# A change to a kernel

A Trainium2 kernel in Tile for eight cores. Each change is traced through the code before it is run; then its result is given, and at the end why.

## The inputs

From the reference program:

~~~python
kernel_name = 'mk_xattn_ffn_d1_seqx_r4_37f202'
~~~

The reference program's inputs, by name, type and shape, before any split over the cores:

~~~text
x: bfloat16 [8, 112, 256]
ctx_1024: bfloat16 [8, 375, 256]
L0_ffn_gate_w: bfloat16 [256, 8]
L0_ffn_w1: bfloat16 [8, 256, 1024]
L0_ffn_b1: bfloat16 [8, 1024]
L0_ffn_w2: bfloat16 [8, 1024, 256]
L0_ffn_b2: bfloat16 [8, 256]
~~~

## The kernel

This version passes the check below.

~~~python
from concourse import mybir
from concourse.replica_groups import CoreAddress, get_dma_mask_from_physical, logical_to_physical_core_id
F32 = mybir.dt.float32
F16 = mybir.dt.float16
BF = mybir.dt.bfloat16
U32 = mybir.dt.uint32
I32 = mybir.dt.int32
ACTF = mybir.ActivationFunctionType
OP = mybir.AluOpType
AX = mybir.AxisListType
T, D, V, E, FF = 112, 256, 375, 8, 1024
NB, JB = 3, 16
CAP = NB * JB
NB2 = 4
MW = 2 * NB * JB + 2
VP, VJ = 125, 3
G = E + 1
EPS = 1e-5
NARM = 512
ALL8 = ("core_a", "core_b", "hbm")
def input_shard_spec():
    return {
        "x": (ALL8, None, None),
        "ctx_1024": (ALL8, None, None),
        "L0_ffn_w1": (ALL8, None, None),
        "L0_ffn_b1": (ALL8, None),
        "L0_ffn_w2": (ALL8, None, None),
        "L0_ffn_b2": (ALL8, None),
    }
def peer_masks(chip, node):
    phys = [logical_to_physical_core_id(8 * chip + r, node) for r in range(8)]
    return [get_dma_mask_from_physical(phys[r], phys[0]) for r in range(1, 8)]
def kernel(tc, ins, outs):
    nc = tc.nc
    x_in, ctx_in = ins["x"], ins["ctx_1024"]
    gw_in = ins["L0_ffn_gate_w"]
    w1_in, b1_in, w2_in, b2_in = (ins["L0_ffn_" + n] for n in ("w1", "b1", "w2", "b2"))
    out = outs[0]
    pe, dve, act, pool = nc.tensor, nc.vector, nc.scalar, nc.gpsimd
    with (
        tc.sbuf_pool(name="sb", bufs=1) as sb,
        tc.psum_pool(name="psH", bufs=3) as psH,
        tc.psum_pool(name="psY", bufs=3) as psY,
        tc.psum_pool(name="psC", bufs=1) as psC,
    ):
        recv = sb.tile([128, E, MW], BF, name="recv")
        recv_t = recv[:, :, :2 * CAP].rearrange("p r (k i j) -> p r k i j", k=2, i=NB)
        recv2 = sb.tile([128, E, 2, NB2, JB], BF, name="recv2")
        yr2 = sb.tile([128, NB2, D], BF, name="yrb")
        every2 = sb.tile([T, E, D], BF, name="every2")
        yr = [sb.tile([128, D], BF, name=f"yr{i}") for i in range(NB)]
        near = sb.tile([T, 3, D], BF, name="near")
        far = sb.tile([T, 4, D], BF, name="far")
        shared = [recv[:], *[t[:] for t in yr], near[:], far[:], recv2[:], yr2[:], every2[:]]
        def dummies(n, ps=psY, cols=512):
            d_ps = ps.tile([128, 512], F32, name="d_ps", tag="y" if ps is psY else "h")
            for _ in range(n):
                pe.matmul(d_ps[:, :cols], lhsT=zeros[:, :128], rhs=zeros[:, :cols], start=True, stop=True)
        with (
            tc.collective(replica_groups=[list(range(8))], shared_outs=shared, sems=NB + 6) as cc,
            tc.manual_schedule(),
        ):
            x_sb = sb.tile([T, D], BF, name="x_sb")
            nc.sync.dma_start(out=x_sb[:], in_=x_in[0])
            ctx = sb.tile([VP, VJ, D], BF, name="ctx")
            nc.scalar.dma_start(out=ctx[:], in_=ctx_in[0].rearrange("(p j) d -> p j d", j=VJ))
            gw = sb.tile([128, 2, E], BF, name="gw")
            nc.sync.dma_start(out=gw[:], in_=gw_in[:, :].rearrange("(k p) e -> p k e", p=128))
            b1r = sb.tile([8, 128], BF, name="b1r")
            nc.sync.dma_start(out=b1r[:], in_=b1_in[0].rearrange("(c p) -> c p", p=128))
            b2r = sb.tile([1, D], BF, name="b2r")
            nc.sync.dma_start(out=b2r[:], in_=b2_in[:, :])
            w1 = sb.tile([128, 2, FF], BF, name="w1")
            nc.sync.dma_start(out=w1[:], in_=w1_in[0].rearrange("(k p) f -> p k f", p=128))
            w2 = sb.tile([128, 8, D], BF, name="w2")
            nc.sync.dma_start(out=w2[:], in_=w2_in[0].rearrange("(c p) d -> p c d", p=128))
            act.preload_act_table_set("natural_log_exp_and_others")
            zeros = sb.tile([128, 512], BF, name="zeros")
            dve.memset(zeros[:], 0.0)
            avg = sb.tile([128, 128], BF, name="avg")
            dve.memset(avg[:], 1.0 / D)
            ident = sb.tile([128, 128], BF, name="ident")
            pool.memset(ident[:], 1.0)
            pool.affine_select(out=ident[:], in_=ident[:], compare_op=OP.is_equal, fill=0.0,
                               base=0, pattern=[[-1, 128]], channel_multiplier=1)
            identh = sb.tile([128, 128], F16, name="identh")
            dve.tensor_copy(out=identh[:], in_=ident[:])
            mhalf = sb.tile([T, 1], F32, name="mhalf")
            dve.memset(mhalf[:], -0.5)
            ones_h = sb.tile([1, 128], F16, name="ones_h")
            dve.memset(ones_h[:], 1.0)
            ones_t = sb.tile([T, 128], F16, name="ones_t")
            dve.memset(ones_t[:], 1.0)
            ones_b = sb.tile([1, 128], BF, name="ones_b")
            dve.memset(ones_b[:], 1.0)
            gg = sb.tile([128, 2, 2, G], F16, name="gg")
            dve.memset(gg[:, :, 0, E:G], 1.0 / D)
            dve.memset(gg[:, :, 1, E:G], 0.0)
            utri = sb.tile([T, T], F16, name="utri")
            pool.memset(utri[:], 1.0)
            pool.affine_select(out=utri[:], in_=utri[:], compare_op=OP.is_ge, fill=0.0,
                               base=0, pattern=[[1, T]], channel_multiplier=-1)
            iota_e = sb.tile([T, E], U32, name="iota_e")
            pool.iota(iota_e[:], pattern=[[1, E]], base=0, channel_multiplier=0)
            base_e = sb.tile([1, E], F16, name="base_e")
            pool.iota(base_e[:], pattern=[[128, E]], base=0, channel_multiplier=0,
                      allow_small_or_imprecise_dtypes=True)
            dummies(6)
            st1 = sb.tile([T, 6], F32, name="st1")
            dve.bn_stats(out=st1[:], in_=x_sb[:])
            mv1 = sb.tile([T, 2], F32, name="mv1")
            dve.bn_aggr(out=mv1[:], in_=st1[:])
            xch = sb.tile([T, D], F16, name="xch")
            dve.tensor_scalar(out=xch[:], in0=x_sb[:], scalar1=mv1[:, 0:1], scalar2=None, op0=OP.subtract)
            xcl = sb.tile([T, D], F16, name="xcl")
            dve.scalar_tensor_tensor(out=xcl[:], in0=x_sb[:], scalar=mv1[:, 0:1], in1=xch[:],
                                     op0=OP.subtract, op1=OP.subtract)
            nmx1 = sb.tile([T, 1], F32, name="nmx1")
            rs1 = sb.tile([T, 1], F32, name="rs1")
            pool.tensor_scalar(out=rs1[:], in0=mv1[:, 1:2], scalar1=EPS, scalar2=None, op0=OP.add)
            pool.tensor_tensor(out=rs1[:], in0=rs1[:], in1=mhalf[:], op=OP.pow)
            nrs1 = sb.tile([T, 1], F32, name="nrs1")
            pool.tensor_scalar(out=nrs1[:], in0=rs1[:], scalar1=-1.0, scalar2=None, op0=OP.mult)
            pool.tensor_scalar(out=nmx1[:], in0=mv1[:, 0:1], scalar1=-1.0, scalar2=None, op0=OP.mult)
            iota_s = sb.tile([T, NB, E, JB], F16, name="iota_s")
            pool.iota(iota_s[:], pattern=[[JB, NB], [128, E], [1, JB]], base=1, channel_multiplier=0,
                      allow_small_or_imprecise_dtypes=True)
            ctxT = sb.tile([128, 2, VJ, VP], BF, name="ctxT")
            cps = [psH.tile([128, VJ, 128], BF, name="c_ps", tag="h") for _ in range(2)]
            xh_ps = psC.tile([128, 2, T], F16, name="xh_ps", tag="c0")
            for k in range(2):
                for j in range(VJ):
                    pe.transpose(cps[k][:, j, :VP], ctx[:, j, k * 128:(k + 1) * 128], ident[:VP, :VP])
                if k == 0:
                    for kk in range(2):
                        pe.transpose(xh_ps[:, kk, :], xch[:, kk * 128:(kk + 1) * 128], identh[:T, :T])
            gm_ps = psY.tile([128, E], F32, name="gm_ps", tag="y")
            for k in range(2):
                pe.matmul(gm_ps[:], lhsT=avg[:], rhs=gw[:, k, :], start=(k == 0), stop=(k == 1))
            xl_ps = psC.tile([128, 2, T], F16, name="xl_ps", tag="c1")
            for k in range(2):
                pe.transpose(xl_ps[:, k, :], xcl[:, k * 128:(k + 1) * 128], identh[:T, :T])
            dve.tensor_copy(out=ctxT[:, 0, :, :], in_=cps[0][:, :, :VP])
            act.copy(out=ctxT[:, 1, :, :], in_=cps[1][:, :, :VP])
            xhT = sb.tile([128, 2, T], F16, name="xhT")
            dve.tensor_copy(out=xhT[:], in_=xh_ps[:])
            xlT = sb.tile([128, 2, T], F16, name="xlT")
            act.copy(out=xlT[:], in_=xl_ps[:])
            s_ps = psH.tile([T, VJ, VP], F32, name="s_ps", tag="h")
            for n, (lhs, k) in enumerate(((xhT, 0), (xhT, 1), (xlT, 0), (xlT, 1))):
                pe.matmul(s_ps[:], lhsT=lhs[:, k, :], rhs=ctxT[:, k, :, :], start=(n == 0), stop=(n == 3))
            gc = sb.tile([128, 2, E], F32, name="gc")
            dve.tensor_tensor(out=gc[:], in0=gw[:], in1=gm_ps[:, None, :].broadcast_to([128, 2, E]), op=OP.subtract)
            dve.tensor_copy(out=gg[:, :, 0, :E], in_=gc[:])
            dve.tensor_tensor(out=gg[:, :, 1, :E], in0=gc[:], in1=gg[:, :, 0, :E], op=OP.subtract)
            cg_ps = psY.tile([VP, VJ, 2, G], F32, name="cg_ps", tag="y")
            for j in range(VJ):
                for k in range(2):
                    pe.matmul(cg_ps[:, j, :, :], lhsT=ctxT[:, k, j, :], rhs=gg[:, k, :, :], start=(k == 0), stop=(k == 1))
            xg_ps = psY.tile([T, 2, G], F32, name="xg_ps", tag="y")
            for k in range(2):
                pe.matmul(xg_ps[:], lhsT=xhT[:, k, :], rhs=gg[:, k, :, :], start=(k == 0), stop=False)
            for k in range(2):
                pe.matmul(xg_ps[:, 0, :], lhsT=xlT[:, k, :], rhs=gg[:, k, 0, :], start=False, stop=(k == 1))
            dummies(3, psH)
            nmx = sb.tile([T, 1], F32, name="nmx")
            junk = sb.tile([T, VJ, VP], BF, name="junk")
            dve.tensor_scalar(out=junk[:], in0=s_ps[:], scalar1=nrs1[:], scalar2=3.0e38,
                              op0=OP.mult, op1=OP.min, accum_out=nmx[:])
            prob = sb.tile([T, VJ, VP], F16, name="prob")
            ssum = sb.tile([T, 1], F32, name="ssum")
            act.activation(out=prob[:], in_=s_ps[:], func=ACTF.Exp, bias=nmx[:], scale=rs1[:], accum_out=ssum[:])
            cg = sb.tile([VP, VJ, G], F32, name="cg")
            dve.tensor_reduce(out=cg[:], in_=cg_ps[:].rearrange("p j h g -> p j g h"), op=OP.add, axis=AX.X)
            cgh = sb.tile([VP, VJ, G], F16, name="cgh")
            dve.tensor_copy(out=cgh[:], in_=cg[:])
            cgl = sb.tile([VP, VJ, G], F16, name="cgl")
            dve.tensor_tensor(out=cgl[:], in0=cg[:], in1=cgh[:], op=OP.subtract)
            xl = sb.tile([T, G], F32, name="xl")
            dve.tensor_reduce(out=xl[:], in_=xg_ps[:].rearrange("p h g -> p g h"), op=OP.add, axis=AX.X)
            pT_ps = psC.tile([VP, VJ, T], F16, name="pT_ps", tag="c0")
            for j in range(VJ):
                pe.transpose(pT_ps[:, j, :], prob[:, j, :], identh[:T, :T])
            rsum = sb.tile([T, 1], F32, name="rsum")
            dve.reciprocal(out=rsum[:], in_=ssum[:])
            dgh = sb.tile([T, T], F16, name="dgh")
            dve.tensor_scalar(out=dgh[:], in0=identh[:T, :T], scalar1=ssum[:], scalar2=None, op0=OP.mult)
            pT = sb.tile([VP, VJ, T], F16, name="pT")
            dve.tensor_copy(out=pT[:], in_=pT_ps[:])
            lp_ps = psC.tile([T, G], F32, name="lp_ps", tag="c1")
            for n, (g, j) in enumerate([(g, j) for g in (cgh, cgl) for j in range(VJ)]):
                pe.matmul(lp_ps[:], lhsT=pT[:, j, :], rhs=g[:, j, :], start=(n == 0), stop=(n == 5))
            u_ps = psY.tile([T, D], F32, name="u_ps", tag="y")
            pe.matmul(u_ps[:], lhsT=dgh[:], rhs=x_sb[:], start=True, stop=False)
            for j in range(VJ):
                pe.matmul(u_ps[:], lhsT=pT[:, j, :], rhs=ctx[:, j, :], start=False, stop=(j == VJ - 1))
            lg = sb.tile([T, G], F32, name="lg")
            dve.scalar_tensor_tensor(out=lg[:], in0=lp_ps[:], scalar=rsum[:], in1=xl[:], op0=OP.mult, op1=OP.add)
            mx8 = sb.tile([T, 8], F32, name="mx8")
            dve.max(out=mx8[:], in_=lg[:, :E])
            d2 = sb.tile([T, 1], F32, name="d2")
            dve.tensor_scalar(out=d2[:], in0=lg[:, E:G], scalar1=lg[:, E:G], scalar2=-1.0, op0=OP.mult, op1=OP.mult)
            ix8 = sb.tile([T, 8], U32, name="ix8")
            dve.max_index(out=ix8[:], in_max=mx8[:], in_values=lg[:, :E])
            nd2 = sb.tile([T, 1], F32, name="nd2")
            dve.tensor_scalar(out=nd2[:], in0=d2[:], scalar1=EPS, scalar2=None, op0=OP.add)
            oneh = sb.tile([T, E], F16, name="oneh")
            dve.tensor_tensor(out=oneh[:], in0=iota_e[:], in1=ix8[:, 0:1].broadcast_to([T, E]), op=OP.is_equal)
            m2 = sb.tile([T, 1], F32, name="m2")
            dve.tensor_tensor(out=m2[:], in0=lg[:, E:G], in1=mv1[:, 0:1], op=OP.add)
            pos_ps = psC.tile([T, E], F32, name="pos_ps", tag="c0")
            pe.matmul(pos_ps[:], lhsT=ones_h[:, :T], rhs=base_e[:], start=True, stop=False)
            pe.matmul(pos_ps[:], lhsT=utri[:], rhs=oneh[:], start=False, stop=True)
            cnt_ps = psC.tile([128, E], F32, name="cnt_ps", tag="c1")
            pe.matmul(cnt_ps[:], lhsT=ones_t[:], rhs=oneh[:], start=True, stop=True)
            sq = sb.tile([T, D], F32, name="sq")
            vs2 = sb.tile([T, 1], F32, name="vs2")
            act.activation(out=sq[:], in_=u_ps[:], func=ACTF.Square, bias=nmx1[:], scale=rsum[:], accum_out=vs2[:])
            lnv = sb.tile([T, 1], F32, name="lnv")
            act.activation(out=lnv[:], in_=vs2[:], func=ACTF.Ln, bias=nd2[:], scale=1.0 / D)
            rs2 = sb.tile([T, 1], F32, name="rs2")
            act.activation(out=rs2[:], in_=lnv[:], func=ACTF.Exp, scale=-0.5)
            x2 = sb.tile([T, D], F32, name="x2")
            act.activation(out=x2[:], in_=u_ps[:], func=ACTF.Copy, scale=rsum[:])
            junk8 = sb.tile([T, E], F32, name="junk8")
            slot = sb.tile([T, 1], F32, name="slot")
            dve.tensor_tensor_reduce(out=junk8[:], in0=pos_ps[:], in1=oneh[:], scale=1.0, scalar=0.0,
                                     op0=OP.mult, op1=OP.add, accum_out=slot[:])
            xc2 = sb.tile([T, D], F16, name="xc2")
            dve.tensor_scalar(out=xc2[:], in0=u_ps[:], scalar1=rsum[:], scalar2=m2[:], op0=OP.mult, op1=OP.subtract)
            P = sb.tile([T, NB, E, JB], F16, name="P")
            dve.tensor_scalar(out=P[:], in0=iota_s[:], scalar1=slot[:], scalar2=rs2[:], op0=OP.is_equal, op1=OP.mult)
            msg = sb.tile([128, E, MW], BF, name="msg")
            msg_t = msg[:, :, :2 * CAP].rearrange("p r (k i j) -> p r k i j", k=2, i=NB)
            cnt8 = sb.tile([128, E], F32, name="cnt8")
            dve.max(out=cnt8[:], in_=cnt_ps[:])
            dve.tensor_copy(out=msg[:, :, 2 * CAP:], in_=cnt8[:, None, 0:1].broadcast_to([128, E, 2]))
            dummies(3, psH)
            for k in range(2):
                g_ps = psH.tile([128, NB, E, JB], F32, name="g_ps", tag="h")
                pe.matmul(g_ps[:], lhsT=xc2[:, k * 128:(k + 1) * 128], rhs=P[:], start=True, stop=True)
                dst = msg_t[:, :, k, :, :].rearrange("p e i j -> p i e j")
                if k == 0:
                    dve.tensor_copy(out=dst, in_=g_ps[:])
                else:
                    act.copy(out=dst, in_=g_ps[:])
            cc.remote_dma_broadcast_einops(recv[:], msg[:], remote_sem=cc.sems[0], rearrange="R p S f -> S p R f")
            cc.wait_inc(cc.sems[0], 16, acquire=[recv[:]])
            nb = sb.tile([T, 1], F32, name="nb")
            dve.tensor_scalar(out=nb[:], in0=mx8[:, 0:1], scalar1=rs2[:], scalar2=-1.0, op0=OP.mult, op1=OP.mult)
            wsum = sb.tile([T, 1], F32, name="wsum")
            act.activation(out=junk8[:], in_=lg[:, :E], func=ACTF.Exp, bias=nb[:], scale=rs2[:], accum_out=wsum[:])
            b1T_ps = psC.tile([128, 8], BF, name="b1T_ps", tag="c1")
            pe.transpose(b1T_ps[:], b1r[:], ident[:8, :8])
            b1T = sb.tile([128, 8], F32, name="b1T")
            dve.tensor_copy(out=b1T[:], in_=b1T_ps[:])
            wt = sb.tile([T, 1], F32, name="wt")
            dve.tensor_tensor(out=wsum[:], in0=wsum[:], in1=rs2[:], op=OP.mult)
            dve.reciprocal(out=wt[:], in_=wsum[:])
            act.preload_act_table(ACTF.Gelu)
            y_ps = [psY.tile([128, D], F32, name=f"y_ps{i}", tag="y") for i in range(NB)]
            for i in range(NB):
                pe.matmul(y_ps[i][:], lhsT=ones_b[:], rhs=b2r[:], start=True, stop=False)
            PT = sb.tile([128, NB, T], F16, name="PT")
            pt_ps = psC.tile([128, NB, T], F16, name="pt_ps", tag="c0")
            for i in range(NB):
                pe.transpose(pt_ps[:, i, :], P[:, i, :, :], identh[:T, :T])
            dve.tensor_copy(out=PT[:], in_=pt_ps[:])
            most = sb.tile([1, E], F32, name="most")
            dve.tensor_copy(out=most[:], in_=recv[0:1, :, 2 * CAP])
            dve.max(out=most[:], in_=most[:])
            most_i = sb.tile([1, 1], I32, name="most_i")
            dve.tensor_copy(out=most_i[:], in_=most[:, 0:1])
            hT = [sb.tile([128, NB, 128], BF, name=f"hT{c}") for c in range(8)]
            def up(c):
                h_ps = psH.tile([128, NB, E, JB], F32, name="h_ps", tag="h")
                for k in range(2):
                    pe.matmul(h_ps[:], lhsT=w1[:, k, c * 128:(c + 1) * 128],
                              rhs=recv_t[:, :, k, :, :].rearrange("p r i j -> p i r j"),
                              start=(k == 0), stop=(k == 1))
                act.activation(out=hT[c][:], in_=h_ps[:].rearrange("p i r j -> p i (r j)"),
                               func=ACTF.Gelu, bias=b1T[:, c:c + 1], scale=1.0)
            def down(c, blocks):
                for i in blocks:
                    pe.matmul(y_ps[i][:], lhsT=hT[c][:, i, :], rhs=w2[:, c, :], start=False, stop=(c == 7))
            for c in range(8):
                up(c)
                if c >= 2:
                    down(c - 2, range(NB - 1))
            for i in range(NB - 1):
                down(6, [i])
                down(7, [i])
            for c in range(8):
                down(c, [NB - 1])
            yb = [sb.tile([128, D], BF, name=f"yb{i}") for i in range(NB)]
            o_ps = psC.tile([T, D], F32, name="o_ps", tag="c1")
            for i in range(NB):
                dve.tensor_copy(out=yb[i][:], in_=y_ps[i][:])
                cc.remote_dma_broadcast_einops(yr[i][:], yb[i][:], remote_sem=cc.sems[1 + i],
                                               rearrange="R (S a) f -> S (R a) f")
                cc.wait_inc(cc.sems[1 + i], 16, acquire=[yr[i][:]])
            for i in range(NB):
                pe.matmul(o_ps[:], lhsT=PT[:, i, :], rhs=yr[i][:], start=(i == 0), stop=(i == NB - 1))
            res = sb.tile([T, D], BF, name="res")
            dve.scalar_tensor_tensor(out=res[:], in0=o_ps[:], scalar=wt[:], in1=x2[:], op0=OP.mult, op1=OP.add)
            masks = [bin(m).count("1") for m in peer_masks(0, 0)]
            for arm in tc.SwitchCoreId([mybir.EngineType.Pool, mybir.EngineType.SP], n=NARM):
                rank = arm.logical % 8
                if rank == 0:
                    nc.sync.dma_start(out=out[0], in_=res[:])
                    cc.wait_inc(cc.sems[NB + 1], sum(masks[:3]), acquire=[near[:]])
                    nc.sync.dma_start(out=out[1:4, :, :].rearrange("r p f -> p r f"), in_=near[:])
                    cc.wait_inc(cc.sems[NB + 2], sum(masks[3:]), acquire=[far[:]])
                    nc.sync.dma_start(out=out[4:, :, :].rearrange("r p f -> p r f"), in_=far[:])
                else:
                    phys = logical_to_physical_core_id(arm.logical - rank, arm.node_id_4)
                    to = CoreAddress.from_physical(phys)
                    dst = near[:, rank - 1, :] if rank < 4 else far[:, rank - 4, :]
                    cc.remote_dma(dst, res[:], remote_sem=cc.sems[NB + 1 + rank // 4], pid=to.pnc,
                                  routing_id=to.rid, dma_engine_mask=get_dma_mask_from_physical(arm.pa.phys, phys))
            over = nc.values_load(most_i[0:1, 0:1])
            with tc.If(over > CAP):
                base = sb.tile([T, D], F32, name="base")
                dve.scalar_tensor_tensor(out=base[:], in0=o_ps[:], scalar=wt[:], in1=x2[:], op0=OP.mult, op1=OP.add)
                iota2 = sb.tile([T, NB2, E, JB], F16, name="iota2")
                pool.iota(iota2[:], pattern=[[JB, NB2], [128, E], [1, JB]], base=CAP + 1, channel_multiplier=0,
                          allow_small_or_imprecise_dtypes=True)
                P2 = sb.tile([T, NB2, E, JB], F16, name="P2")
                dve.tensor_scalar(out=P2[:], in0=iota2[:], scalar1=slot[:], scalar2=rs2[:],
                                  op0=OP.is_equal, op1=OP.mult)
                msg2 = sb.tile([128, E, 2, NB2, JB], BF, name="msg2")
                for k in range(2):
                    g_ps = psH.tile([128, NB2, E, JB], F32, name="g2_ps", tag="h")
                    pe.matmul(g_ps[:], lhsT=xc2[:, k * 128:(k + 1) * 128], rhs=P2[:], start=True, stop=True)
                    dve.tensor_copy(out=msg2[:, :, k, :, :].rearrange("p e i j -> p i e j"), in_=g_ps[:])
                cc.remote_dma_broadcast_einops(recv2[:].rearrange("p r k i j -> p r (k i j)"),
                                               msg2[:].rearrange("p s k i j -> p s (k i j)"),
                                               remote_sem=cc.sems[NB + 3], rearrange="R p S f -> S p R f")
                cc.wait_inc(cc.sems[NB + 3], 16, acquire=[recv2[:]])
                PT2 = sb.tile([128, NB2, T], F16, name="PT2")
                pt_ps = psC.tile([128, NB2, T], F16, name="pt2_ps", tag="c0")
                for i in range(NB2):
                    pe.transpose(pt_ps[:, i, :], P2[:, i, :, :], identh[:T, :T])
                dve.tensor_copy(out=PT2[:], in_=pt_ps[:])
                y2_ps = [psY.tile([128, 2, D], F32, name=f"y2_ps{i}", tag="y") for i in range(2)]
                hT2 = [sb.tile([128, NB2, 128], BF, name=f"hTb{c}") for c in range(8)]
                for c in range(8):
                    h_ps = psH.tile([128, NB2, E, JB], F32, name="h2_ps", tag="h")
                    for k in range(2):
                        pe.matmul(h_ps[:], lhsT=w1[:, k, c * 128:(c + 1) * 128],
                                  rhs=recv2[:, :, k, :, :].rearrange("p r i j -> p i r j"),
                                  start=(k == 0), stop=(k == 1))
                    act.activation(out=hT2[c][:], in_=h_ps[:].rearrange("p i r j -> p i (r j)"),
                                   func=ACTF.Gelu, bias=b1T[:, c:c + 1], scale=1.0)
                for i in range(NB2):
                    pe.matmul(y2_ps[i // 2][:, i % 2, :], lhsT=ones_b[:], rhs=b2r[:], start=True, stop=False)
                    for c in range(8):
                        pe.matmul(y2_ps[i // 2][:, i % 2, :], lhsT=hT2[c][:, i, :], rhs=w2[:, c, :],
                                  start=False, stop=(c == 7))
                yb2 = sb.tile([128, NB2, D], BF, name="yb2")
                for i in range(2):
                    dve.tensor_copy(out=yb2[:, 2 * i:2 * i + 2, :], in_=y2_ps[i][:])
                cc.remote_dma_broadcast_einops(yr2[:].rearrange("p i d -> p (i d)"),
                                               yb2[:].rearrange("p i d -> p (i d)"), remote_sem=cc.sems[NB + 4],
                                               rearrange="R (S a) f -> S (R a) f")
                cc.wait_inc(cc.sems[NB + 4], 16, acquire=[yr2[:]])
                o2_ps = psY.tile([T, D], F32, name="o2_ps", tag="y")
                for i in range(NB2):
                    pe.matmul(o2_ps[:], lhsT=PT2[:, i, :], rhs=yr2[:, i, :], start=(i == 0), stop=(i == NB2 - 1))
                res2 = sb.tile([T, D], BF, name="res2")
                dve.scalar_tensor_tensor(out=res2[:], in0=o2_ps[:], scalar=wt[:], in1=base[:],
                                         op0=OP.mult, op1=OP.add)
                cc.remote_dma_broadcast_einops(every2[:], res2[:], remote_sem=cc.sems[NB + 5],
                                               repeat="R p f -> S p R f")
                cc.wait_inc(cc.sems[NB + 5], 16, acquire=[every2[:]])
                nc.sync.dma_start(out=out[:, :, :].rearrange("r p f -> p r f"), in_=every2[:])
~~~

## The check

Each version is built for the chip and then run in the instruction-level simulator with its race detector on. The run must end, and the outputs must be finite and agree with the reference within bounds. A version can fail by a data race, a semaphore race, a deadlock, NaN or inf, wrong values, a read of memory that it has not written, or a refusal by the build. The simulator fills memory that was never written with NaN and refuses most reads of bytes that still belong to an earlier tile. Tile gives a tile its slot at its first write; tiles of one tag take their slots in the order in which the code first writes them, while other ready work may be reordered; a deadlock over slots is found when the kernel is built. The race detector takes semaphore waits and drains, with what follows from them, as order. Queue order serves between TensorE's matmuls and transposes, except in the row-tile case below; on another engine it does not order a compute instruction's write after an earlier compute instruction's read, whatever the distance. It also counts as data races, when nothing orders them, two engines on one PSUM bank and 32-partition quadrant, reads included; two matmuls from different row tiles of one tiling mode into one bank and quadrant; and two Pool instructions in which different Q7 cores both read or both write the same 16 partitions, the cores being counted from each operand's start partition. A wait on an engine's compute instruction covers its earlier compute instructions. Most reads of SBUF or PSUM bytes last written under another tensor's name are refused, padding included.

## Change 1, to the kernel above

~~~diff
--- before.py
+++ after.py
@@ -220,8 +220,6 @@
             act.activation(out=lnv[:], in_=vs2[:], func=ACTF.Ln, bias=nd2[:], scale=1.0 / D)
             rs2 = sb.tile([T, 1], F32, name="rs2")
             act.activation(out=rs2[:], in_=lnv[:], func=ACTF.Exp, scale=-0.5)
-            x2 = sb.tile([T, D], F32, name="x2")
-            act.activation(out=x2[:], in_=u_ps[:], func=ACTF.Copy, scale=rsum[:])
             junk8 = sb.tile([T, E], F32, name="junk8")
             slot = sb.tile([T, 1], F32, name="slot")
             dve.tensor_tensor_reduce(out=junk8[:], in0=pos_ps[:], in1=oneh[:], scale=1.0, scalar=0.0,
@@ -235,7 +233,7 @@
             cnt8 = sb.tile([128, E], F32, name="cnt8")
             dve.max(out=cnt8[:], in_=cnt_ps[:])
             dve.tensor_copy(out=msg[:, :, 2 * CAP:], in_=cnt8[:, None, 0:1].broadcast_to([128, E, 2]))
-            dummies(3, psH)
+            dummies(4, psH)
             for k in range(2):
                 g_ps = psH.tile([128, NB, E, JB], F32, name="g_ps", tag="h")
                 pe.matmul(g_ps[:], lhsT=xc2[:, k * 128:(k + 1) * 128], rhs=P[:], start=True, stop=True)
@@ -266,6 +264,9 @@
             for i in range(NB):
                 pe.transpose(pt_ps[:, i, :], P[:, i, :, :], identh[:T, :T])
             dve.tensor_copy(out=PT[:], in_=pt_ps[:])
+            dummies(3, psH)
+            x2 = sb.tile([T, D], F32, name="x2")
+            dve.tensor_scalar(out=x2[:], in0=u_ps[:], scalar1=rsum[:], scalar2=None, op0=OP.mult)
             most = sb.tile([1, E], F32, name="most")
             dve.tensor_copy(out=most[:], in_=recv[0:1, :, 2 * CAP])
             dve.max(out=most[:], in_=most[:])
@@ -287,10 +288,11 @@
                 up(c)
                 if c >= 2:
                     down(c - 2, range(NB - 1))
-            for i in range(NB - 1):
-                down(6, [i])
-                down(7, [i])
-            for c in range(8):
+            down(6, range(NB - 1))
+            down(0, [NB - 1])
+            down(1, [NB - 1])
+            down(7, range(NB - 1))
+            for c in range(2, 8):
                 down(c, [NB - 1])
             yb = [sb.tile([128, D], BF, name=f"yb{i}") for i in range(NB)]
             o_ps = psC.tile([T, D], F32, name="o_ps", tag="c1")
~~~

### Trace

1. The diff, in order.
 - The ACT `x2` copy of `u_ps` is removed (SBUF `x2`, one bank of tag "y").
 - `dummies(3, psH)` becomes `dummies(4, psH)` (tag "h").
 - After the `PT` copy come `dummies(3, psH)` and `x2` as a DVE `tensor_scalar` from `u_ps` with `rsum`.
 - The tail of `down` is reordered (`y_ps[0..2]`, `hT`, `w2`).

2. Removed ACT `x2`. Its readers are `res` and, in the If, `base`. Both stand after the new write, under the same name, and the tile is still `[T, D]` F32. The ACT neighbours `rs2` and `junk8` do not read `x2`. The act wrote `Copy(rsum * u)`; the DVE writes `u * rsum` in fp32, the same value.

3. `dummies(4, psH)`. One `d_ps` takes one "h" slot, and the loop runs four matmuls of 512 fp32 columns, one whole 2 KiB bank, each with `start=True, stop=True`. `zeros` is `[128, 512]` and written by the early memset. Nothing reads `d_ps`, so its slot frees after the last write. The next tiles are two `g_ps` on three slots, which closes.

4. The added `dummies(3, psH)`. One more "h" tile comes between the second `g_ps` and the first `h_ps`. The `g_ps` readers, `dve.tensor_copy(out=dst...)` and `act.copy`, do not depend on any later "h" tile. Rotation goes d, g, g, d, h0, h1: each new one waits only for an older evacuation. No circle here.

5. Operands of the new `x2`. Input `u_ps` is a PSUM fp32 `[112, 256]`, the only tensor input; `rsum` is a `[T, 1]` F32 pointer scalar; the output is SBUF. The Trainium skill's PSUM page lets VectorE read any dtype and take one PSUM tensor input. `rsum` is written once by `reciprocal`. ACT `sq` also reads this bank; it is the same tensor, and Tile serializes two engines on one bank within a tensor, as for `xc2`.

6. Does the later read of `u_ps` collide with the slots of "y"? There are three slots. Writers in order: early `d_ps`, `gm_ps`, `cg_ps`, `xg_ps`, `u_ps`, `y_ps0`, `y_ps1`, `y_ps2`. With rotation: 0, 1, 2, 0, 1, 2, 0, 1. So `y_ps2` falls on the bank of `u_ps`; with a free pool the count is the same, since `u_ps`, `y_ps0` and `y_ps1` fill three slots. The write `pe.matmul(y_ps[i][:], lhsT=ones_b[:], rhs=b2r[:], start=True, stop=False)` for i=2 must follow the new `x2`, though it is written above it.

7. Is that a circle? `x2` needs `u_ps` and `rsum`, neither of which needs `y_ps2`. In strictly written order DVE would put `x2` behind `PT`, `PT` needs the `pt_ps` transposes, and those stand behind the `y_ps2` matmul on PE: a circle. Data dependencies alone give none: `pt_ps` is in psC "c0", needing `pos_ps` read by the slot reduction, and `P`. Under the stated slot rule only first writes of one tag keep their order, while ready work may pass. Transposes, `PT`, the "h" dummies and `x2` may run ahead of the blocked `y_ps2` matmul; then `u_ps` is released. What `tc.manual_schedule()` does to that freedom is not printed, so a residual risk stays.

8. If `y_ps2` waits, who else waits? First `up(0)` needs `recv`, `w1` and "h"; `down(0, range(2))` uses only `y_ps0` and `y_ps1`. Nothing that `x2` needs depends on these.

9. The `down` tail by hand. In the loop c=2 runs down(0), c=5 down(3), c=7 down(5), for blocks 0 and 1. Then down(6) for both, block 2 with c=0 and c=1, down(7) for both with stop, and block 2 with c=2..7. Each block gets c=0..7 once, `stop` last at c=7; the three groups lie in separate banks, each started by its own bias matmul. `hT[0]` and `hT[1]` are written by the first two Gelus. All are full 128-row PE work.

10. Semaphores, remote copies and the If are unchanged in counts. `yb[i]` reads `y_ps[i]` after its c=7 matmul by tracked dependence. `base` reads `x2`, which was written unconditionally.

11. Weighing. The riskiest access is the late read of `u_ps` against the first write of `y_ps2`; the release of `u_ps` after `x2` closes it as a race. The only failure in sight is a slot deadlock, should the written order be kept strictly on each queue. The printed dependencies contain no circle, so a pass is the forecast, with deadlock as the clear alternative.

Verdict before the run: it passes the check (chance of passing: 52 in 100).

### Result

The version deadlocked.

~~~text
concourse.bass_interp.DeadlockException: Deadlock detected!
Tile y_ps2_335 (needed by I-338, InstMatmult from kernel.py::261) is waiting for a slot of tag 'y' of pool 'psY' (bufs=3); all of that tag's slots are held by u_ps_266, y_ps0_333, y_ps1_334.
If the tiles on a line above must be live at the same time, raise bufs= for their tag or give some of them another tag.
Core 0, ins I-341, InstMatmult from kernel.py::265 deadlocked waiting for instruction I-338, InstMatmult from kernel.py::261 to start in instruction I-341
Core 0, ins I-342, InstMatmult from kernel.py::265 deadlocked waiting for instruction I-341, InstMatmult from kernel.py::265 to start in instruction I-342
Core 0, ins I-343, InstMatmult from kernel.py::265 deadlocked waiting for instruction I-342, InstMatmult from kernel.py::265 to start in instruction I-343
Core 0, ins I-344, InstTensorCopy from kernel.py::266 deadlocked waiting for instruction I-342, InstMatmult from kernel.py::265 to complete in instruction I-344
Core 0, ins I-344, InstTensorCopy from kernel.py::266 deadlocked waiting for instruction I-341, InstMatmult from kernel.py::265 to complete in instruction I-344
Core 0, ins I-346, InstMatmult from kernel.py::58 deadlocked waiting for instruction I-343, InstMatmult from kernel.py::265 to start in instruction I-346
Core 0, ins I-347, InstMatmult from kernel.py::58 deadlocked waiting for instruction I-346, InstMatmult from kernel.py::58 to start in instruction I-347
Core 0, ins I-348, InstMatmult from kernel.py::58 deadlocked waiting for instruction I-347, InstMatmult from concourse/kern
~~~

## Trying a fix

Step 7 found this circle: I-338 is the bias matmul into y_ps2_335, refused a "y" slot by u_ps_266; I-341 to I-344 are the `pt_ps` transposes and the `PT` copy, ahead of `x2`. `x2` must stand before the bias matmuls and the `PT` copy.

~~~diff
--- before.py
+++ after.py
@@ -256,4 +256,6 @@
             dve.tensor_tensor(out=wsum[:], in0=wsum[:], in1=rs2[:], op=OP.mult)
             dve.reciprocal(out=wt[:], in_=wsum[:])
+            x2 = sb.tile([T, D], F32, name="x2")
+            dve.tensor_scalar(out=x2[:], in0=u_ps[:], scalar1=rsum[:], scalar2=None, op0=OP.mult)
             act.preload_act_table(ACTF.Gelu)
             y_ps = [psY.tile([128, D], F32, name=f"y_ps{i}", tag="y") for i in range(NB)]
@@ -266,6 +268,4 @@
             dve.tensor_copy(out=PT[:], in_=pt_ps[:])
             dummies(3, psH)
-            x2 = sb.tile([T, D], F32, name="x2")
-            dve.tensor_scalar(out=x2[:], in0=u_ps[:], scalar1=rsum[:], scalar2=None, op0=OP.mult)
             most = sb.tile([1, E], F32, name="most")
             dve.tensor_copy(out=most[:], in_=recv[0:1, :, 2 * CAP])
~~~

On VectorE `x2` now comes before the `PT` copy and needs only `u_ps` and `rsum`, so `u_ps` is released while TensorE waits for the third "y" slot. No tile or byte is added. The four dummies and the three later ones use "h" slots whose holders are evacuated by earlier instructions, and each `y_ps` group still gets c from 0 to 7. A hidden second fault is the remaining, small risk. Chance of passing: 93 in 100.

The patched version passed the check.

The run confirms that the cycle is gone and that no second fault shows, in the simulator only, as the patched version was not run on a chip. The patch cures the fault and gives up only the late place of `x2`. "must stand before the bias matmuls" is too strong: by the printed order, `x2` above the `PT` copy but below those matmuls breaks the circle too, as would the matmuls below `x2`; neither was run.

## Why change 1 failed

Under `tc.manual_schedule()` each engine keeps the written order, so a blocked first write holds everything behind it on its queue. The line is printed, and the message bears the rule out by waits for an instruction "to start". Before the change the readers `sq`, `x2` and `xc2` of `u_ps` all stood far above the bias matmuls, so its slot came free without any work queued behind them.

On a chip. The build stops while the instructions are being ordered, so no program exists and nothing reaches a chip.

The trace in hindsight. Step 7 went wrong. It wrote down the exact cycle, then dismissed it: "Transposes, `PT`, the "h" dummies and `x2` may run ahead of the blocked `y_ps2` matmul". That applied the general licence to reorder ready work to a kernel whose body stands under `tc.manual_schedule()`, a printed line that the step named and left as a "residual risk".

Step 8 asked who else waits and named only `up(0)` and `down`; the `pt_ps` transposes, next on PE after the bias matmuls, were missed. Step 6 was right that `y_ps2` needs the slot of `u_ps`. Step 11 saw deadlock as the alternative and ranked it second; its "The printed dependencies contain no circle" holds for data alone and leaves out the order on the PE and DVE queues. Step 2 called `junk8` an ACT neighbour, though the `tensor_tensor_reduce` that writes it there is a DVE instruction; nothing turns on that. The reordered `down` tail of step 9 also stands in the patched version, which passed.

To carry over. When a change moves the last read of a pool tile later in a kernel under `tc.manual_schedule()`, check whether a first write of the tag that needs its slot stands earlier on a queue ahead of work that the moved read waits for, on its own engine's queue too.
